# A change to a kernel

A Trainium2 kernel in raw Bass. Each change is traced through the code before it is run; then its result is given, and at the end why.

## The inputs

From the reference program:

~~~python
kernel_name = 'mk_adj_seq_d4_adj_r2_19ef88'
~~~

The reference program's inputs, by name, type and shape:

~~~text
x: float32 [128, 128, 256]
adj: float32 [128, 128, 128]
L0_gnn_Wq: float32 [256, 256]
L0_gnn_bq: float32 [256]
L0_gnn_Wk: float32 [256, 256]
L0_gnn_bk: float32 [256]
L0_gnn_Wv: float32 [256, 256]
L0_gnn_bv: float32 [256]
L0_gnn_Wo: float32 [256, 256]
L0_gnn_bo: float32 [256]
L0_gnn_gamma: float32 [256]
L0_gnn_beta: float32 [256]
L1_gnn_fc_w: float32 [256, 256]
L1_gnn_fc_b: float32 [256]
L1_gnn_q_w: float32 [1, 256]
L1_gnn_q_b: float32 [1]
L1_gnn_k_w: float32 [1, 256]
L1_gnn_k_b: float32 [1]
L2_gnn_W_q: float32 [256, 256]
L2_gnn_b_q: float32 [256]
L2_gnn_W_k: float32 [256, 256]
L2_gnn_b_k: float32 [256]
L2_gnn_W_v: float32 [256, 256]
L2_gnn_b_v: float32 [256]
L2_gnn_w_g: float32 [512]
L2_gnn_b_g: float32 []
L3_gnn_W_fc: float32 [256, 256]
L3_gnn_b_fc: float32 [256]
L3_gnn_w_q: float32 [256, 1]
L3_gnn_b_q: float32 [1]
L3_gnn_w_k: float32 [256, 1]
L3_gnn_b_k: float32 [1]
~~~

## The kernel

This version passes the check below. Parts that the changes do not touch are left out, as marked.

~~~python
import concourse.bass as bass
from concourse import mybir
from contextlib import ExitStack
F32 = mybir.dt.float32
F32R = mybir.dt.float32r
ALU = mybir.AluOpType
ACT = mybir.ActivationFunctionType
AX = mybir.AxisListType
P = 128
GROUP = 2
HEADS, HEAD_DIM = 8, 32
HALF = 4
UNITS = GROUP * 2
KT = 2
# ... lines 15 to 57 stand in the diff
ALL_LAGS = [lag for engine in ENGINES for lag, *_ in ORDER[engine]]
FIRST_LAG, LAST_LAG = min(ALL_LAGS), max(ALL_LAGS)
OTHERS = [key for _, key in FILLS if key[0] not in ("scores", "again")]
BANK = {key: OTHER_BANKS[OTHERS.index(key) % len(OTHER_BANKS)] if key in OTHERS else SCORE_BANKS[0] for key in LAG}
# ... lines 62 to 64 left out
        self.no, self.odd = no, odd
    def wait_former(self, engine, semaphore, per_group, back):
        value = per_group * (self.no - back + 1)
        if not isinstance(value, int) or value > 0:
            engine.wait_ge(semaphore, value)
class Setup:
    def __init__(self, fills):
        self.place, self.before, self.count = {}, {}, [0] * BANKS
        held = {}
        for key, bank in fills:
# ... lines 75 to 80 left out
    def after(self, *key):
        return self.place[key][1]
class Turn:
    def __init__(self, t, odd, groups, base):
        self.t, self.odd, self.groups, self.base = t, odd, groups, base
# ... lines 86 to 88 left out
        for lag, name, where, n in ORDER[engine]:
            if self.holds(self.t, lag):
                yield name, where, n, Group(self.t - lag, (self.odd - lag) % 2)
    def after(self, G, *key):
        b = BANK[key]
        t = G.no + LAG[key]
        more = [ROUND[b].index(k) <= ROUND[b].index(key) for k in ROUND[b]]
        if not isinstance(t, int):
            return t * len(ROUND[b]) + (self.base[b] + sum(more) - sum(LAG[k] for k in ROUND[b]))
        return self.base[b] + sum(min(max(t - LAG[k] + m, 0), self.groups) for k, m in zip(ROUND[b], more))
# ... lines 99 to 107 left out
def build_kernel(nc, ins, out):
    GRAPHS, NODES, DIM = ins["x"].shape
    assert NODES == P and DIM == KT * P and GRAPHS % GROUP == 0
    GROUPS = GRAPHS // GROUP
    WIDE = DIM + 2
# ... lines 113 to 115 left out
    with ExitStack() as ctx:
        def sb(name, shape, dt=F32):
            return ctx.enter_context(nc.sbuf_tensor(name, shape, dt))
        def sem(name):
            return ctx.enter_context(nc.semaphore(name))
        ctx.enter_context(nc.allow_non_contiguous_dma(reason="weight columns, once"))
        banks = ctx.enter_context(nc.psum_tensor("banks", [P, BANKS, 512], F32))
        bank = [banks[:, b, :] for b in range(BANKS)]
        filled = [sem(f"filled{b}") for b in range(BANKS)]
# ... lines 125 to 128 left out
        x_2b = sb("x_2b", [P, 2, GROUP, DIM])
        x_3 = sb("x_3", [P, 2, GROUP, DIM])
        x_out = sb("x_out", [P, GROUP, DIM])
        adj = sb("adj", [P, 2, GROUP, P])
        adj_m = sb("adj_m", [P, 2, GROUP, P])
        adj_n = sb("adj_n", [P, 2, GROUP, P])
        adj_t = sb("adj_t", [P, 2, GROUP, P])
        adj_0 = sb("adj_0", [P, 2, GROUP, P])
        adj_2 = sb("adj_2", [P, 2, GROUP, P])
        penalty = {n: sb(f"penalty_{n}", [P, GROUP, P]) for n in "13"}
        weight_of = {"A": adj_0, "B": adj_2}
        xt_hi = {n: sb(f"xt_hi_{n}", [P, KT, GROUP * P], F32R) for n in "0123"}
        xt_lo = {n: sb(f"xt_lo_{n}", [P, KT, GROUP * P], F32R) for n in "0123"}
        qt = {s: sb(f"qt_{s}", [P, 2, KT, GROUP * P]) for s in "AB"}
        kt = {s: sb(f"kt_{s}", [P, 2, KT, GROUP * P]) for s in "AB"}
        v = {"A": sb("v_A", [P, 2, GROUP, DIM]), "B": sb("v_B", [P, 2, GROUP, WIDE])}
# ... lines 145 to 159 stand in the diff
        f_neg_max = {n: sb(f"f_neg_max_{n}", [P, GROUP]) for n in "13"}
# ... lines 161 to 164 left out
        rstd = sb("rstd", [P, GROUP])
# ... lines 166 to 174 stand in the diff
        SOURCE = {"q0": "L0_gnn_Wq", "k0": "L0_gnn_Wk", "v0": "L0_gnn_Wv", "o0": "L0_gnn_Wo", "f1": "L1_gnn_fc_w",
                  "q2": "L2_gnn_W_q", "k2": "L2_gnn_W_k", "v2": "L2_gnn_W_v", "f3": "L3_gnn_W_fc"}
# ... lines 177 to 180 left out
        bias_cols = {n: sb(f"bias_{n}", [P, KT]) for n in ("q0", "k0", "q2", "k2")}
# ... lines 182 to 185 left out
        soul_w = sb("soul_w", [P, KT, 2])
# ... lines 187 to 193 stand in the diff
        setup_act, setup_dve = sem("setup_act"), sem("setup_dve")
        xt_hi_ready = {n: sem(f"xt_hi_ready_{n}") for n in "0123"}
        xt_ready = {n: sem(f"xt_ready_{n}") for n in "0123"}
        qt_ready = {s: sem(f"qt_ready_{s}") for s in "AB"}
        kt_ready = {s: sem(f"kt_ready_{s}") for s in "AB"}
# ... lines 199 to 217 stand in the diff
        qk_ready = {n: sem(f"qk_ready_{n}") for n in "13"}
# ... lines 219 to 225 left out
        adjt_ready = sem("adjt_ready")
# ... lines 227 to 234 stand in the diff
            return ins[name].partition_broadcast(P)
        small = [(bias_cols["q0"][:, :], column("L0_gnn_bq")), (bias_cols["k0"][:, :], column("L0_gnn_bk")),
# ... lines 237 to 253 left out
        both = range(KT)
        ACT_STEPS = ([("hi", n, k) for n in TURNED for k in both] + [("w3_t", "", k) for k in both]
                     + [("hi", n, "all") for n in DIRECT] + [("hi", "soul", "all")]
# ... lines 257 to 264 stand in the diff
        SETUP_DONE = len(DVE_STEPS)
        setup_fills = []
        for i, key in enumerate(["t_q0", "t_k0", "t_v0", "t_o0", "t_f1", "t_f3", "qk1", "qk3", "c1", "c3", "out_bias"]):
# ... lines 268 to 280 left out
        def last_reader(key, g):
# ... lines 282 to 292 stand in the diff
                return v_ready[stream], V_PARTS[stream] * g + n + 1
            if name in ("q", "k"):
                return (qt_ready if name == "q" else kt_ready)[stream], KT * (g + 1)
            if name == "fc":
                return fp_ready[where], GROUP * g + n + 1
# ... lines 298 to 310 stand in the diff
                pe.wait_ge(*last_reader(former, g))
        def cols(n, width=P):
            return slice(n * width, (n + 1) * width)
# ... lines 314 to 333 left out
        def _(pool):
            pool.memset(ident[:, :], 0.0).then_inc(const_ready, 1)
            pool.wait_ge(const_ready, 1)
            pool.affine_select(out=ident[:, :], in_=ident[:, :], compare_op=ALU.not_equal, fill=1.0,
# ... lines 338 to 352 stand in the diff
            def make_penalty(layer, source, G):
                G.wait_former(pool, masked[layer], GROUP, 1)
                pool.wait_ge(adj_m_ready if source is adj_m else adj_n_ready, G.no + 1)
# ... lines 356 to 414 left out
        def _(act):
# ... lines 416 to 423 left out
            for k in range(KT):
                b = setup.bank("t_f3", k)
                act.wait_ge(filled[b], setup.after("t_f3", k))
                act.activation(w3_t[:, k, :], bank[b][:, 0:DIM], ACT.Copy
                               ).then_inc(setup_act, 1)
# ... lines 429 to 435 stand in the diff
                    act.wait_ge(filled[b], setup.after("qk" + n, k))
                    act.activation(w_hi["f" + n][:, k, DIM:WIDE], bank[b][:, 0:2], ACT.Copy, scale=-1.0
                                   ).then_inc(setup_act, 1)
            def turn(turn):
                for name, where, n, G in turn.steps("scalar"):
                    key = (name, where, n)
                    if key in BANK:
# ... lines 443 to 450 stand in the diff
                        act.wait_ge(filled[b], turn.after(G, *key))
# ... lines 452 to 459 stand in the diff
                                       ).then_inc(xt_hi_ready[where], 1)
                    elif name == "k":
# ... lines 462 to 491 left out
                    elif name == "turn_p":
                        act.wait_ge(filled[b], turn.after(G, *key))
                        act.activation(fpt[where][:, :, :].rearrange("p g n -> p (g n)"), bank[b][:, 0:GROUP * P],
# ... lines 495 to 502 stand in the diff
        def _(dve):
            def low_part(out_tile, src, hi_tile):
                return dve.tensor_tensor(out_tile, src, hi_tile.bitcast(F32), ALU.subtract)
            dve.wait_ge(raw_landed, 16 * len(RAW_ORDER))
            for n in TURNED:
                for k in range(KT):
                    b = setup.bank("t_" + n, k)
                    dve.wait_ge(setup_act, act_step["hi", n, k])
                    low_part(w_lo[n][:, k, 0:DIM], bank[b][:, 0:DIM], w_hi[n][:, k, 0:DIM]
                             ).then_inc(setup_dve, 1)
            for n in DIRECT:
                dve.wait_ge(setup_act, act_step["hi", n, "all"])
# ... lines 515 to 523 stand in the diff
                    dve.wait_ge(setup_act, act_step["hi", "qk" + n, k])
                    dve.scalar_tensor_tensor(w_lo["f" + n][:, k, DIM:WIDE], bank[b][:, 0:2], -1.0,
                                             w_hi["f" + n][:, k, DIM:WIDE].bitcast(F32), ALU.mult, ALU.subtract
                                             ).then_inc(setup_dve, 1)
            dve.memset(soul_b[:, 1:2], 0.0).then_inc(setup_dve, 1)
# ... lines 529 to 536 stand in the diff
                dve.tensor_tensor(qk_b[n][:, :], bank[b][:, 0:2], qk_b[n][:, :], ALU.add
                                  ).then_inc(setup_dve, 1)
                dve.wait_ge(setup_dve, dve_step["sum", n, ""])
                dve.tensor_scalar(qk_b[n][:, :], qk_b[n][:, :], -1.0, None, ALU.mult).then_inc(setup_dve, 1)
            b = setup.bank("out_bias", 0)
            dve.wait_ge(filled[b], setup.after("out_bias", 0))
# ... lines 543 to 549 stand in the diff
                b = BANK[key]
# ... lines 551 to 581 left out
            def turn(turn):
                for name, where, n, G in turn.steps("vector"):
# ... lines 584 to 586 left out
                    if name == "max":
                        dve.wait_ge(filled[SCORE_BANKS[0]], turn.after(G, "scores", where, 0))
                        dve.tensor_reduce(least[where][:, n, :], bank[SCORE_BANKS[n]].rearrange("p (u m) -> p u m", u=UNITS),
# ... lines 590 to 625 stand in the diff
                        else:
# ... lines 627 to 640 left out
                    elif name == "norm":
# ... lines 642 to 644 left out
                        for g in range(GROUP):
                            dve.wait_ge(centred, GROUP * G.no + g + 1)
                            x = x_1[:, G.odd, g, :]
# ... lines 648 to 657 stand in the diff
                        low_part(xt_lo[where][:, :, :].rearrange("p k n -> p (k n)"), bank[b][:, :],
# ... lines 659 to 666 left out
                    elif name == "mix":
# ... lines 668 to 681 stand in the diff
        @block.tensor
        def _(pe):
# ... lines 684 to 733 left out
            def row_group(r, n=HEAD_DIM):
                return slice(r * HEAD_DIM, r * HEAD_DIM + n)
            def scores(s, G, turn):
# ... lines 737 to 747 stand in the diff
                    g, half = divmod(u, 2)
                    for r in range(HALF):
                        last = pe.matmul(bank[SCORE_BANKS[r]][:, cols(u)], left[row_group(r), G.odd, half, cols(g)],
# ... lines 751 to 773 stand in the diff
            def use(s, G, to):
                pe.wait_ge(v_ready[s], V_PARTS[s] * (G.no + 1))
                pe.wait_ge(weighed[s], HALF * (G.no + 1))
                for u in range(UNITS):
                    g, half = divmod(u, 2)
                    for r in range(HALF):
                        head = (half * HALF + r) * HEAD_DIM
                        last = pe.matmul(to[row_group(r), cols(u)], v[s][:, G.odd, g, head:head + HEAD_DIM],
                                         weights[s][:, r, cols(u)], start=True, stop=True)
# ... lines 783 to 790 stand in the diff
                    key = (name, where, n)
# ... lines 792 to 803 left out
            def other(name, layer, n, G, to):
                if name == "use":
# ... lines 806 to 814 stand in the diff
# ... lines 815 to 843 left out
                if name == "out_proj":
                    pe.wait_ge(ot_lo_ready, G.no + 1)
                    return three_pass(to[:, 0:DIM],
# ... lines 847 to 856 stand in the diff
# ... lines 857 to 865 left out
                if name == "mix":
                    pe.wait_ge(fpt_ready[layer], G.no + 1)
                    for g in range(GROUP):
                        last = pe.matmul(to[:, cols(g, DIM)], fpt[layer][:, g, :], fp[layer][:, g, 0:DIM],
# ... lines 870 to 881 stand in the diff
# ... lines 882 to 902 left out
~~~

## The check

Each version is built for the chip and then run in the instruction-level simulator with its race detector on. The run must end, and the outputs must be finite and agree with the reference within bounds. A version can fail by a data race, a semaphore race, a deadlock, NaN or inf, wrong values, a read of memory that it has not written, or a refusal by the build. The simulator fills memory that was never written with NaN and refuses most reads of bytes that still belong to an earlier tile.

## Change 1, to the kernel above

~~~diff
--- before.py
+++ after.py
@@ -15,43 +15,38 @@
 BANKS = 8
 ADJ_MIN, ADJ_EPS, LN_EPS, PENALTY, SLOPE = 1e-8, 1e-9, 1e-5, 1e9, 0.01
 SCALE = 1.0 / float(HEAD_DIM) ** 0.5
+SLOTS = 8
 SCORE_BANKS = (0, 1, 2, 3)
 OTHER_BANKS = (4, 5, 6, 7)
-ORDER = {
-    "tensor": [
-        (4, "mask", "3", 0), (3, "scores", "B", 0), (1, "den", "A", 0), (1, "use", "A", 0), (0, "v", "0", 0),
-        (4, "turn_p", "3", 0), (0, "q", "0", 0), (4, "mix", "3", 0), (1, "out_proj", "0", 0), (2, "turn_x", "2", 0),
-        (3, "turn_max", "B", 0), (1, "out_proj", "0", 1), (3, "again", "B", 0), (3, "shift", "B", 0),
-        (0, "k", "0", 0), (2, "k", "2", 0), (2, "q", "2", 0), (1, "turn_x", "1", 0), (0, "scores", "A", 0),
-        (3, "den", "B", 0), (3, "use", "B", 0), (1, "fc", "1", 0), (1, "fc", "1", 1), (3, "turn_back", "2", 0),
-        (2, "v", "2", 0), (1, "mask", "1", 0), (0, "adj_t", "", 0), (3, "turn_x", "3", 0), (2, "v", "2", 1),
-        (0, "turn_max", "A", 0), (0, "again", "A", 0), (0, "shift", "A", 0), (3, "fc", "3", 0), (1, "turn_p", "1", 0),
-        (3, "fc", "3", 1), (2, "turn_rows", "2", 0), (1, "mix", "1", 0), (-1, "turn_x", "0", 0)],
-    "vector": [
-        (3, "heads", "B", 0), (0, "max", "A", 2), (0, "max", "A", 3), (1, "qk", "1", 0), (3, "turn_back", "2", 0),
-        (0, "max_parts", "A", 0), (1, "mask", "1", 0), (0, "turn_max", "A", 0), (3, "turn_x", "3", 0),
-        (2, "ac", "2", 0), (0, "weigh", "A", 0), (0, "weigh", "A", 1), (0, "weigh", "A", 2), (3, "qk", "3", 0),
-        (0, "weigh", "A", 3), (1, "mix", "1", 0), (-1, "turn_x", "0", 0), (3, "mask", "3", 0), (2, "max", "B", 0),
-        (2, "max", "B", 1), (0, "heads", "A", 0), (2, "max", "B", 2), (2, "max", "B", 3), (0, "split", "A", 0),
-        (2, "max_parts", "B", 0), (3, "mix", "3", 0), (0, "out_proj", "0", 0), (2, "turn_max", "B", 0),
-        (1, "turn_x", "2", 0), (0, "out_proj", "0", 1), (2, "weigh", "B", 0), (2, "weigh", "B", 1),
-        (0, "norm", "", 0), (2, "weigh", "B", 2), (2, "weigh", "B", 3), (0, "turn_x", "1", 0), (-1, "max", "A", 0),
-        (-1, "max", "A", 1)],
-    "scalar": [
-        (1, "fc", "1", 1), (2, "v", "2", 0), (3, "turn_x", "3", 0), (0, "adj_t", "", 0), (2, "v", "2", 1),
-        (1, "exp", "1", 0), (0, "soft", "A", 0), (0, "soft", "A", 1), (3, "fc", "3", 0), (1, "turn_p", "1", 0),
-        (0, "soft", "A", 2), (3, "fc", "3", 1), (0, "soft", "A", 3), (2, "turn_rows", "2", 0), (-1, "turn_x", "0", 0),
-        (3, "exp", "3", 0), (3, "turn_p", "3", 0), (0, "split", "A", 0), (-1, "v", "0", 0), (-1, "q", "0", 0),
-        (1, "turn_x", "2", 0), (2, "soft", "B", 0), (2, "soft", "B", 1), (2, "soft", "B", 2), (2, "soft", "B", 3),
-        (-1, "k", "0", 0), (1, "k", "2", 0), (1, "q", "2", 0), (0, "turn_x", "1", 0), (0, "fc", "1", 0)],
-    "gpsimd": [
-        (0, "bias", "0", 0), (1, "bias", "1", 0), (3, "bias", "3", 0), (1, "adj_n", "", 0), (2, "penalty", "3", 0),
-        (0, "rstd", "", 0), (1, "bias", "2", 0), (-1, "adj_m", "", 0), (1, "adj_2", "", 0), (0, "penalty", "1", 0)],
-    "sync": [
-        (-1, "load", "", 0), (4, "store", "", 0)],
-}
+def plan():
+    steps = [(-5, "load", "", 0), (0.0, "turn_x", "0", 0), (0.3, "bias", "0", 0), (0.2, "adj_t", "", 0),
+             (0.9, "k", "0", 0), (1.4, "q", "0", 0), (1.9, "v", "0", 0),
+             (7.0, "adj_m", "", 0), (9.4, "penalty", "1", 0), (8.7, "rstd", "", 0), (9.0, "norm", "", 0),
+             (9.6, "turn_x", "1", 0), (9.9, "bias", "1", 0), (10.5, "fc", "1", 0), (10.9, "fc", "1", 1),
+             (11.3, "qk", "1", 0), (11.8, "mask", "1", 0), (12.4, "exp", "1", 0), (13.2, "turn_p", "1", 0),
+             (13.9, "mix", "1", 0), (14.2, "adj_n", "", 0), (15.0, "adj_2", "", 0), (14.8, "turn_x", "2", 0),
+             (15.1, "bias", "2", 0), (15.7, "k", "2", 0), (16.2, "q", "2", 0),
+             (16.7, "v", "2", 0), (17.1, "v", "2", 1), (17.6, "ac", "2", 0), (18.0, "turn_rows", "2", 0),
+             (24.0, "penalty", "3", 0), (28.0, "turn_x", "3", 0), (28.3, "bias", "3", 0),
+             (28.9, "fc", "3", 0), (29.3, "fc", "3", 1), (29.7, "qk", "3", 0), (30.2, "mask", "3", 0),
+             (30.8, "exp", "3", 0), (31.6, "turn_p", "3", 0), (32.3, "mix", "3", 0), (33.1, "store", "", 0)]
+    for s, start in (("A", 2.6), ("B", 22.6)):
+        steps += [(start, "scores", s, 0), (start + 1.1, "max_parts", s, 0), (start + 1.15, "again", s, 0),
+                  (start + 1.5, "turn_max", s, 0), (start + 1.9, "shift", s, 0), (start + 3.0, "use", s, 0),
+                  (start + 3.3, "den", s, 0)]
+        for r in range(HALF):
+            steps += [(start + 0.3 + 0.18 * r, "max", s, r), (start + 2.0 + 0.14 * r, "soft", s, r),
+                      (start + 2.2 + 0.18 * r, "weigh", s, r)]
+    steps += [(6.6, "wide", "A", 0), (7.4, "split", "A", 0), (7.9, "out_proj", "0", 0), (8.2, "out_proj", "0", 1),
+              (26.6, "turn_den", "B", 0), (27.1, "turn_back", "2", 0)]
+    return steps
+LATER = {}
+def order(engine):
+    timed = [(at + LATER.get((engine, name, where), 0), name, where, n) for at, name, where, n in plan()]
+    return [(int(at // SLOTS), name, where, n) for at, name, where, n in sorted(timed, key=lambda step: step[0] % SLOTS)]
 ENGINES = ("tensor", "vector", "scalar", "gpsimd", "sync")
-FILL_NAMES = ("scores", "again", "turn_max", "use", "den", "adj_t", "turn_x", "k", "q", "v", "fc", "mask", "turn_p",
+ORDER = {engine: order(engine) for engine in ENGINES}
+FILL_NAMES = ("scores", "again", "turn_max", "use", "den", "wide", "turn_den", "adj_t", "turn_x", "k", "q", "v", "fc", "mask", "turn_p",
               "mix", "turn_rows", "out_proj", "turn_back")
 FILLS = [(lag, (name, where, n)) for lag, name, where, n in ORDER["tensor"] if name in FILL_NAMES]
 LAG = {key: lag for lag, key in FILLS}
@@ -145,15 +140,19 @@
         scratch = sb("scratch", [P, 5120])
         weights = {s: sb(f"weights_{s}", [P, HALF, UNITS * P]) for s in "AB"}
         least = {s: sb(f"least_{s}", [P, HALF, UNITS]) for s in "AB"}
-        least_parts = {s: sb(f"least_parts_{s}", [P, HALF, HEAD_DIM], F32R) for s in "AB"}
+        top = sb("top", [P, HALF, UNITS])
+        least_cols = {s: sb(f"least_cols_{s}", [P, HALF, HEAD_DIM]) for s in "AB"}
         least_rows = {s: sb(f"least_rows_{s}", [P, UNITS, P], F32R) for s in "AB"}
-        inv_den = {s: sb(f"inv_den_{s}", [P, GROUP * DIM]) for s in "AB"}
-        ot = {s: sb(f"ot_{s}", [P, GROUP, DIM]) for s in "AB"}
+        heads = {s: sb(f"heads_{s}", [P, GROUP, DIM]) for s in "AB"}
+        inv_den = sb("inv_den", [P, P])
+        den_rows = sb("den_rows", [P, P])
+        inv_head = sb("inv_head", [P, UNITS, HALF])
+        ot = sb("ot", [P, GROUP, DIM])
         ot_hi = sb("ot_hi", [P, GROUP, DIM], F32R)
         ot_lo = sb("ot_lo", [P, GROUP, DIM], F32R)
-        ac_sum = sb("ac_sum", [P, GROUP, 2])
-        ac_cols = sb("ac_cols", [P, GROUP, HALF, 2 * HEAD_DIM], F32R)
-        ac_rows = sb("ac_rows", [P, 2, GROUP * P], F32R)
+        ac = sb("ac", [P, 2, GROUP, 2])
+        c_cols = sb("c_cols", [P, HALF, HEAD_DIM])
+        c_rows = sb("c_rows", [P, P], F32R)
         fp = {n: sb(f"fp_{n}", [P, GROUP, WIDE]) for n in "13"}
         logits = {n: sb(f"logits_{n}", [P, GROUP, P]) for n in "13"}
         fpt = {n: sb(f"fpt_{n}", [P, GROUP, P]) for n in "13"}
@@ -166,9 +165,11 @@
         one, big, adj_eps, ln_eps, minus_half = (
             sb(name, [P, 1]) for name in ("one", "big", "adj_eps", "ln_eps", "minus_half"))
         ident = sb("ident", [P, P])
-        ones = sb("ones", [P, HEAD_DIM])
+        sums = sb("sums", [P, UNITS, HEAD_DIM])
+        spread = sb("spread", [P, UNITS, HALF, HEAD_DIM])
         minus = sb("minus", [P, P], F32R)
-        pick_all = sb("pick_all", [P, UNITS, HALF, 2])
+        minus_row = sb("minus_row", [P, GROUP, P], F32R)
+        pick_all = sb("pick_all", [P, UNITS, HALF])
         pick = sb("pick", [P, UNITS])
         w_hi = {n: sb(f"w_hi_{n}", [P, KT, WIDE], F32R) for n in ("q0", "k0", "v0", "o0", "f1", "q2", "k2", "v2", "f3")}
         w_lo = {n: sb(f"w_lo_{n}", [P, KT, WIDE], F32R) for n in w_hi}
@@ -187,7 +188,7 @@
         soul_b = sb("soul_b", [P, 2])
         rows = {n: sb(f"row_{n}", [P, DIM]) for n in ("gamma", "beta", "b1", "b2", "b3")}
         out_bias = sb("out_bias", [P, DIM])
-        CONSTANTS = 14
+        CONSTANTS = 20
         x_landed, adj_landed, stored = sem("x_landed"), sem("adj_landed"), sem("stored")
         raw_landed, small_landed = sem("raw_landed"), sem("small_landed")
         const_ready = sem("const_ready")
@@ -199,19 +200,20 @@
         v_ready = {s: sem(f"v_ready_{s}") for s in "AB"}
         V_PARTS = {"A": 1, "B": GROUP}
         maxed = {s: sem(f"maxed_{s}") for s in "AB"}
-        least_hi_ready = {s: sem(f"least_hi_ready_{s}") for s in "AB"}
+        topped = sem("topped")
         least_ready = {s: sem(f"least_ready_{s}") for s in "AB"}
         rows_ready = {s: sem(f"rows_ready_{s}") for s in "AB"}
         exped = {s: sem(f"exped_{s}") for s in "AB"}
         weighed = {s: sem(f"weighed_{s}") for s in "AB"}
-        inverted = {s: sem(f"inverted_{s}") for s in "AB"}
-        ot_ready = {s: sem(f"ot_ready_{s}") for s in "AB"}
+        heads_ready = {s: sem(f"heads_ready_{s}") for s in "AB"}
+        inverted, den_rows_ready, head_inverted = sem("inverted"), sem("den_rows_ready"), sem("head_inverted")
+        ot_ready = sem("ot_ready")
         ot_hi_ready, ot_lo_ready = sem("ot_hi_ready"), sem("ot_lo_ready")
         summed, stats_ready, moments_ready = sem("summed"), sem("stats_ready"), sem("moments_ready")
         var_ready, rstd_ready = sem("var_ready"), sem("rstd_ready")
         centred, x1_ready = sem("centred"), sem("x1_ready")
         x2_ready = sem("x2_ready")
-        x3_ready = sem("x3_ready")
+        x3_scaled, x3_ready = sem("x3_scaled"), sem("x3_ready")
         x_biased = {n: sem(f"x_biased_{n}") for n in "0123"}
         out_ready = sem("out_ready")
         fp_ready = {n: sem(f"fp_ready_{n}") for n in "13"}
@@ -227,8 +229,7 @@
         adj_m_ready, adj_n_ready = sem("adj_m_ready"), sem("adj_n_ready")
         one_minus = {n: sem(f"one_minus_{n}") for n in "13"}
         penalty_ready = {n: sem(f"penalty_ready_{n}") for n in "13"}
-        ac_summed, ac_hi_ready, ac_ready, ac_rows_ready = (
-            sem("ac_summed"), sem("ac_hi_ready"), sem("ac_ready"), sem("ac_rows_ready"))
+        ac_ready, c_cols_ready, c_rows_ready = sem("ac_ready"), sem("c_cols_ready"), sem("c_rows_ready")
         def column(name):
             return ins[name].rearrange("(k p) -> p k", p=P)
         def row(name):
@@ -257,8 +258,9 @@
                      + [("hi", "qk" + n, k) for n in "13" for k in both])
         DVE_STEPS = ([("lo", n, k) for n in TURNED for k in both] + [("lo", n, "all") for n in DIRECT]
                      + [("lo", "soul", "all")] + [("lo", "qk" + n, k) for n in "13" for k in both]
-                     + [("zero", "", ""), ("scale", "q0", ""), ("scale", "q2", ""), ("scale", "soul_b", ""),
-                        ("sum", "1", ""), ("neg", "1", ""), ("sum", "3", ""), ("neg", "3", ""), ("out_bias", "", ""), ("pick", "", "")])
+                     + [("zero", "", ""), ("scale", "q0", ""), ("scale", "q2", ""),
+                        ("sum", "1", ""), ("neg", "1", ""), ("sum", "3", ""), ("neg", "3", ""), ("out_bias", "", ""), ("pick", "", ""),
+                        ("minus_row", "", "")])
         STREAM = {"0": "A", "2": "B"}
         act_step = {key: i + 1 for i, key in enumerate(ACT_STEPS)}
         dve_step = {key: i + 1 for i, key in enumerate(DVE_STEPS)}
@@ -282,11 +284,15 @@
             name, where, n = key
             stream = STREAM.get(where)
             if name in ("scores", "again"):
-                return (maxed if name == "scores" else exped)[where], HALF * (g + 1)
+                return (maxed if name == "scores" else weighed)[where], HALF * (g + 1)
             if name == "turn_max":
-                return rows_ready[where], g + 1
-            if name in ("use", "den"):
-                return (ot_ready if name == "use" else inverted)[where], g + 1
+                return rows_ready[where], UNITS * (g + 1)
+            if name == "use":
+                return heads_ready[where], g + 1
+            if name == "den":
+                return (inverted if where == "A" else den_rows_ready), g + 1
+            if name in ("wide", "turn_den"):
+                return (ot_ready if name == "wide" else head_inverted), g + 1
             if name == "adj_t":
                 return adjt_ready, g + 1
             if name == "v":
@@ -298,13 +304,13 @@
             if name == "out_proj":
                 return summed, GROUP * g + n + 1
             if name == "turn_back":
-                return x3_ready, g + 1
+                return x3_scaled, g + 1
             if name == "mask":
                 return masked[where], GROUP * (g + 1)
             if name == "mix":
                 return (x2_ready if where == "1" else out_ready), GROUP * (g + 1)
             return {"turn_x": xt_ready.get(where), "turn_p": fpt_ready.get(where),
-                    "turn_rows": ac_rows_ready}[name], g + 1
+                    "turn_rows": c_rows_ready}[name], g + 1
         def wait_drained(pe, turn, G, *key):
             former, g = turn.former(G, *key)
             if former is not None:
@@ -338,15 +344,22 @@
                                base=0, pattern=[[-1, P]], channel_multiplier=1).then_inc(const_ready, 1)
             for tile, value in ((one, 1.0), (big, PENALTY), (adj_eps, ADJ_EPS), (ln_eps, LN_EPS), (minus_half, -0.5)):
                 pool.memset(tile[:, :], value).then_inc(const_ready, 1)
-            pool.memset(ac_cols[:, :, :, :].bitcast(F32), 1.0).then_inc(const_ready, 1)
+            pool.memset(c_cols[:, :, :], 0.0).then_inc(const_ready, 1)
             for s in "AB":
-                pool.memset(least_parts[s][:, :, :].bitcast(F32), 0.0).then_inc(const_ready, 1)
-            pool.memset(ones[:, :], 1.0).then_inc(const_ready, 1)
+                pool.memset(least_cols[s][:, :, :], 0.0).then_inc(const_ready, 1)
             pool.memset(minus[:, :].bitcast(F32), -1.0).then_inc(const_ready, 1)
-            pool.memset(pick_all[:, :, :, :], 0.0).then_inc(const_ready, 1)
-            pool.wait_ge(const_ready, CONSTANTS - 1)
-            pool.affine_select(out=pick_all[:, :, :, :], in_=pick_all[:, :, :, :], compare_op=ALU.not_equal, fill=1.0,
-                               base=0, pattern=[[-1, UNITS], [-HEAD_DIM, HALF], [-UNITS, 2]], channel_multiplier=1
+            pool.memset(pick_all[:, :, :], 0.0).then_inc(const_ready, 1)
+            pool.memset(spread[:, :, :, :], 0.0).then_inc(const_ready, 1)
+            pool.memset(sums[:, :, :], 0.0).then_inc(const_ready, 1)
+            pool.wait_ge(const_ready, CONSTANTS - 6)
+            part = HEAD_DIM // UNITS
+            for u in range(UNITS):
+                pool.memset(sums[:, u, u * part:(u + 1) * part], 1.0).then_inc(const_ready, 1)
+            pool.affine_select(out=spread[:, :, :, :], in_=spread[:, :, :, :], compare_op=ALU.not_equal, fill=1.0,
+                               base=0, pattern=[[-part, UNITS], [-HEAD_DIM, HALF], [0, HEAD_DIM]], channel_multiplier=1
+                               ).then_inc(const_ready, 1)
+            pool.affine_select(out=pick_all[:, :, :], in_=pick_all[:, :, :], compare_op=ALU.not_equal, fill=1.0,
+                               base=0, pattern=[[-1, UNITS], [-HEAD_DIM, HALF]], channel_multiplier=1
                                ).then_inc(const_ready, 1)
             def everywhere(cell, shape=(P, GROUP, P)):
                 return cell[:, :].unsqueeze(2).broadcast_to(list(shape))
@@ -429,7 +442,7 @@
             for n in DIRECT:
                 act.activation(w_hi[n][:, :, 0:DIM], raw[n], ACT.Copy).then_inc(setup_act, 1)
             act.wait_ge(small_landed, SMALL_DONE)
-            act.activation(w_hi["v2"][:, :, DIM:WIDE], soul_w[:, :, :], ACT.Copy, scale=-1.0).then_inc(setup_act, 1)
+            act.activation(w_hi["v2"][:, :, DIM:WIDE], soul_w[:, :, :], ACT.Copy).then_inc(setup_act, 1)
             for n in "13":
                 for k in range(KT):
                     b = setup.bank("qk" + n, k)
@@ -443,8 +456,29 @@
                         b = BANK[key]
                     if name == "soft":
                         act.wait_ge(filled[SCORE_BANKS[0]], turn.after(G, "again", where, 0))
-                        act.activation(weights[where][:, n, :], bank[SCORE_BANKS[n]][:, :], ACT.Exp, scale=-1.0
-                                       ).then_inc(exped[where], 1)
+                        to = bank[SCORE_BANKS[n]]
+                        if where == "A":
+                            act.activation(to[:, :], to[:, :], ACT.Exp, scale=-1.0).then_inc(exped["A"], 1)
+                        else:
+                            act.wait_ge(ac_ready, G.no + 1)
+                            for g in range(GROUP):
+                                last = act.activation(to[:, cols(g, 2 * P)], to[:, cols(g, 2 * P)], ACT.Exp,
+                                                      bias=ac[:, G.odd, g, 1:2], scale=-1.0)
+                            last.then_inc(exped["B"], 1)
+                    elif name == "turn_max":
+                        act.wait_ge(filled[b], turn.after(G, *key))
+                        for u in range(UNITS):
+                            act.activation(least_rows[where][:, u, :], bank[b][:, 0:P], ACT.Copy,
+                                           scale=pick[:, u:u + 1]).then_inc(rows_ready[where], 1)
+                    elif name == "use":
+                        if where == "A":
+                            G.wait_former(act, ot_ready, 1, 1)
+                        act.wait_ge(filled[b], turn.after(G, *key))
+                        act.activation(heads[where][:, :, :].rearrange("p g d -> p (g d)"), bank[b][:, :], ACT.Copy
+                                       ).then_inc(heads_ready[where], 1)
+                    elif name == "den":
+                        act.wait_ge(filled[b], turn.after(G, *key))
+                        act.activation(den_rows[:, :], bank[b][:, 0:P], ACT.Copy).then_inc(den_rows_ready, 1)
                     elif name == "adj_t":
                         G.wait_former(act, adj0_ready, 1, 2)
                         G.wait_former(act, adj2_ready, 1, 2)
@@ -452,8 +486,8 @@
                         act.activation(adj_t[:, G.odd, :, :].rearrange("p g m -> p (g m)"), bank[b][:, 0:GROUP * P],
                                        ACT.Copy).then_inc(adjt_ready, 1)
                     elif name == "split":
-                        act.wait_ge(ot_ready["A"], G.no + 1)
-                        act.activation(ot_hi[:, :, :], ot["A"][:, :, :], ACT.Copy).then_inc(ot_hi_ready, 1)
+                        act.wait_ge(ot_ready, G.no + 1)
+                        act.activation(ot_hi[:, :, :], ot[:, :, :], ACT.Copy).then_inc(ot_hi_ready, 1)
                     elif name == "turn_x":
                         act.wait_ge(filled[b], turn.after(G, *key))
                         act.activation(xt_hi[where][:, :, :].rearrange("p k n -> p (k n)"), bank[b][:, :], ACT.Copy
@@ -495,8 +529,7 @@
                                        ACT.Copy).then_inc(fpt_ready[where], 1)
                     elif name == "turn_rows":
                         act.wait_ge(filled[b], turn.after(G, *key))
-                        act.activation(ac_rows[:, :, :].rearrange("p r n -> p (r n)"), bank[b][:, :], ACT.Copy
-                                       ).then_inc(ac_rows_ready, 1)
+                        act.activation(c_rows[:, :], bank[b][:, 0:P], ACT.Copy).then_inc(c_rows_ready, 1)
             act.wait_ge(setup_dve, SETUP_DONE)
             run(act, turn)
         @block.vector
@@ -515,9 +548,7 @@
                 low_part(w_lo[n][:, :, 0:DIM], raw[n], w_hi[n][:, :, 0:DIM]).then_inc(setup_dve, 1)
             dve.wait_ge(small_landed, SMALL_DONE)
             dve.wait_ge(setup_act, act_step["hi", "soul", "all"])
-            dve.scalar_tensor_tensor(w_lo["v2"][:, :, DIM:WIDE], soul_w[:, :, :], -1.0,
-                                     w_hi["v2"][:, :, DIM:WIDE].bitcast(F32), ALU.mult, ALU.subtract
-                                     ).then_inc(setup_dve, 1)
+            low_part(w_lo["v2"][:, :, DIM:WIDE], soul_w[:, :, :], w_hi["v2"][:, :, DIM:WIDE]).then_inc(setup_dve, 1)
             for n in "13":
                 for k in range(KT):
                     b = setup.bank("qk" + n, k)
@@ -529,8 +560,6 @@
             for n in ("q0", "q2"):
                 dve.tensor_scalar(bias_cols[n][:, :], bias_cols[n][:, :], -SCALE, None, ALU.mult
                                   ).then_inc(setup_dve, 1)
-            dve.wait_ge(setup_dve, dve_step["zero", "", ""])
-            dve.tensor_scalar(soul_b[:, :], soul_b[:, :], -1.0, None, ALU.mult).then_inc(setup_dve, 1)
             for n in "13":
                 b = setup.bank("c" + n, 0)
                 dve.wait_ge(filled[b], setup.after("c" + n, 0))
@@ -543,7 +572,10 @@
             dve.tensor_tensor(out_bias[:, :], bank[b][:, 0:DIM], out_bias[:, :], ALU.add
                               ).then_inc(setup_dve, 1)
             dve.wait_ge(const_ready, CONSTANTS)
-            dve.tensor_reduce(pick[:, :], pick_all[:, :, :, :].rearrange("p j r c -> p j (r c)"), axis=AX.X, op=ALU.add
+            dve.tensor_reduce(pick[:, :], pick_all[:, :, :], axis=AX.X, op=ALU.add).then_inc(setup_dve, 1)
+            dve.wait_ge(setup_dve, dve_step["pick", "", ""])
+            dve.tensor_tensor(minus_row[:, :, :], pick[:, 0:GROUP].unsqueeze(2).broadcast_to([P, GROUP, P]),
+                              minus[:, :].bitcast(F32).unsqueeze(1).broadcast_to([P, GROUP, P]), ALU.mult
                               ).then_inc(setup_dve, 1)
             def mask(layer, G, turn):
                 key = ("mask", layer, 0)
@@ -590,36 +622,44 @@
                                           axis=AX.X, op=ALU.min).then_inc(maxed[where], 1)
                     elif name == "max_parts":
                         dve.wait_ge(maxed[where], HALF * (G.no + 1))
-                        dve.tensor_copy(least_parts[where][:, :, 0:UNITS], least[where][:, :, :]
-                                        ).then_inc(least_hi_ready[where], 1)
-                        dve.wait_ge(least_hi_ready[where], G.no + 1)
-                        low_part(least_parts[where][:, :, UNITS:2 * UNITS], least[where][:, :, :],
-                                 least_parts[where][:, :, 0:UNITS]).then_inc(least_ready[where], 1)
-                    elif name == "turn_max":
-                        dve.wait_ge(filled[b], turn.after(G, *key))
-                        dve.tensor_tensor(least_rows[where][:, :, :],
-                                          bank[b][:, 0:P].unsqueeze(1).broadcast_to([P, UNITS, P]),
-                                          pick[:, :].unsqueeze(2).broadcast_to([P, UNITS, P]), ALU.mult
-                                          ).then_inc(rows_ready[where], 1)
+                        if where == "A":
+                            dve.tensor_copy(least_cols["A"][:, :, 0:UNITS], least["A"][:, :, :]
+                                            ).then_inc(least_ready["A"], 1)
+                        else:
+                            dve.wait_ge(ac_ready, G.no + 1)
+                            a = ac[:, G.odd, :, 0:1].unsqueeze(1).broadcast_to([P, HALF, GROUP, 2])
+                            dve.tensor_tensor(top[:, :, :].rearrange("p r (g h) -> p r g h", g=GROUP), a,
+                                              least["B"][:, :, :].rearrange("p r (g h) -> p r g h", g=GROUP),
+                                              ALU.subtract).then_inc(topped, 1)
+                            dve.wait_ge(topped, G.no + 1)
+                            dve.tensor_tensor(least_cols["B"][:, :, 0:UNITS].rearrange("p r (g h) -> p r g h", g=GROUP),
+                                              a, top[:, :, :].rearrange("p r (g h) -> p r g h", g=GROUP),
+                                              ALU.subtract).then_inc(least_ready["B"], 1)
                     elif name == "weigh":
                         if n == 0:
                             dve.wait_ge(adj0_ready if where == "A" else adj2_ready, G.no + 1)
                         dve.wait_ge(exped[where], HALF * G.no + n + 1)
-                        w = weights[where][:, n, :].rearrange("p (g h n) -> p g h n", g=GROUP, h=2)
-                        dve.tensor_tensor(w, w, weight_of[where][:, G.odd, :, :].unsqueeze(2).broadcast_to(
-                            [P, GROUP, 2, P]), ALU.mult).then_inc(weighed[where], 1)
-                    elif name == "heads":
-                        b = BANK["den", where, 0]
-                        dve.wait_ge(filled[b], turn.after(G, "den", where, 0))
-                        dve.reciprocal(inv_den[where][:, :], bank[b]).then_inc(inverted[where], 1)
-                        b = BANK["use", where, 0]
-                        dve.wait_ge(filled[b], turn.after(G, "use", where, 0))
-                        dve.wait_ge(inverted[where], G.no + 1)
-                        dve.tensor_tensor(ot[where][:, :, :].rearrange("p g d -> p (g d)"), bank[b], inv_den[where][:, :],
-                                          ALU.mult).then_inc(ot_ready[where], 1)
+                        units = "p (g h n) -> p g h n"
+                        dve.tensor_tensor(weights[where][:, n, :].rearrange(units, g=GROUP, h=2),
+                                          bank[SCORE_BANKS[n]].rearrange(units, g=GROUP, h=2),
+                                          weight_of[where][:, G.odd, :, :].unsqueeze(2).broadcast_to(
+                                              [P, GROUP, 2, P]), ALU.mult).then_inc(weighed[where], 1)
+                    elif name == "den":
+                        dve.wait_ge(filled[b], turn.after(G, *key))
+                        dve.reciprocal(inv_den[:, :], bank[b][:, 0:P]).then_inc(inverted, 1)
+                    elif name == "wide":
+                        dve.wait_ge(heads_ready["A"], G.no + 1)
+                        dve.wait_ge(filled[b], turn.after(G, *key))
+                        dve.tensor_tensor(ot[:, :, :].rearrange("p g d -> p (g d)"), bank[b],
+                                          heads["A"][:, :, :].rearrange("p g d -> p (g d)"), ALU.mult
+                                          ).then_inc(ot_ready, 1)
+                    elif name == "turn_den":
+                        dve.wait_ge(filled[b], turn.after(G, *key))
+                        dve.reciprocal(inv_head[:, :, :], bank[b][:, 0:P].rearrange(
+                            "p (r u e) -> p u r e", r=HALF, u=UNITS)[:, :, :, 0]).then_inc(head_inverted, 1)
                     elif name == "split":
                         dve.wait_ge(ot_hi_ready, G.no + 1)
-                        low_part(ot_lo[:, :, :], ot["A"][:, :, :], ot_hi[:, :, :]).then_inc(ot_lo_ready, 1)
+                        low_part(ot_lo[:, :, :], ot[:, :, :], ot_hi[:, :, :]).then_inc(ot_lo_ready, 1)
                     elif name == "out_proj":
                         if n == 0:
                             dve.wait_ge(x_biased["0"], G.no + 1)
@@ -648,10 +688,15 @@
                             dve.scalar_tensor_tensor(x, x, rstd[:, g:g + 1], rows["beta"][:, :], ALU.mult, ALU.add
                                                      ).then_inc(x1_ready, 1)
                     elif name == "turn_back":
+                        dve.wait_ge(head_inverted, G.no + 1)
+                        dve.wait_ge(filled[b], turn.after(G, *key))
+                        dve.tensor_tensor(x_3[:, G.odd, :, :].rearrange("p g (h r d) -> p (g h) r d", h=2, r=HALF),
+                                          bank[b].rearrange("p (u r d) -> p u r d", u=UNITS, r=HALF),
+                                          inv_head[:, :, :].unsqueeze(3).broadcast_to([P, UNITS, HALF, HEAD_DIM]),
+                                          ALU.mult).then_inc(x3_scaled, 1)
+                        dve.wait_ge(x3_scaled, G.no + 1)
                         dve.wait_ge(x_biased["2"], G.no + 1)
-                        dve.wait_ge(filled[b], turn.after(G, *key))
-                        dve.tensor_tensor(x_3[:, G.odd, :, :].rearrange("p g d -> p (g d)"), bank[b],
-                                          x_2b[:, G.odd, :, :].rearrange("p g d -> p (g d)"), ALU.add
+                        dve.tensor_tensor(x_3[:, G.odd, :, :], x_3[:, G.odd, :, :], x_2b[:, G.odd, :, :], ALU.add
                                           ).then_inc(x3_ready, 1)
                     elif name == "turn_x":
                         dve.wait_ge(xt_hi_ready[where], G.no + 1)
@@ -668,14 +713,12 @@
                         residual(where, G, turn)
                     elif name == "ac":
                         dve.wait_ge(v_ready["B"], GROUP * (G.no + 1))
-                        dve.tensor_tensor(ac_sum[:, :, :], v["B"][:, G.odd, :, DIM:WIDE],
+                        dve.tensor_tensor(ac[:, G.odd, :, :], v["B"][:, G.odd, :, DIM:WIDE],
                                           soul_b[:, :].unsqueeze(1).broadcast_to([P, GROUP, 2]), ALU.add
-                                          ).then_inc(ac_summed, 1)
-                        dve.wait_ge(ac_summed, G.no + 1)
-                        each = ac_sum[:, :, :].unsqueeze(2).broadcast_to([P, GROUP, HALF, 2])
-                        dve.tensor_copy(ac_cols[:, :, :, 0:6:5], each).then_inc(ac_hi_ready, 1)
-                        dve.wait_ge(ac_hi_ready, G.no + 1)
-                        low_part(ac_cols[:, :, :, 2:8:5], each, ac_cols[:, :, :, 0:6:5]).then_inc(ac_ready, 1)
+                                          ).then_inc(ac_ready, 1)
+                        dve.wait_ge(ac_ready, G.no + 1)
+                        dve.tensor_copy(c_cols[:, :, 0:GROUP], ac[:, G.odd, :, 1].unsqueeze(1).broadcast_to(
+                            [P, HALF, GROUP])).then_inc(c_cols_ready, 1)
             dve.wait_ge(setup_dve, SETUP_DONE)
             dve.wait_ge(const_ready, CONSTANTS)
             run(dve, turn)
@@ -737,11 +780,11 @@
                 pe.wait_ge(qt_ready[s], KT * (G.no + 1))
                 pe.wait_ge(kt_ready[s], KT * (G.no + 1))
                 if s == "B":
-                    pe.wait_ge(ac_rows_ready, G.no + 1)
+                    pe.wait_ge(c_rows_ready, G.no + 1)
                 wait_drained(pe, turn, G, "scores", s, 0)
                 last = products(s, G, qt[s], kt[s])
                 if s == "B":
-                    last = outer_terms(G, 0, 1)
+                    last = column_terms()
                 last.then_inc(filled[SCORE_BANKS[0]], 1)
             def products(s, G, left, right):
                 for u in range(UNITS):
@@ -751,23 +794,22 @@
                                          right[row_group(r), G.odd, half, cols(g)], start=(u == 0), stop=False,
                                          skip_group_check=True)
                 return last
-            def outer_terms(G, left, right):
+            def column_terms():
                 for g in range(GROUP):
                     for r in range(HALF):
-                        last = pe.matmul(bank[SCORE_BANKS[r]][:, cols(g, 2 * P)], ac_rows[row_group(r, 4), left, cols(g)],
-                                         ac_rows[row_group(r, 4), right, cols(g)].unsqueeze(1).broadcast_to([4, 2, P]),
+                        part = row_group(r, GROUP)
+                        last = pe.matmul(bank[SCORE_BANKS[r]][:, cols(g, 2 * P)], minus_row[part, g, :],
+                                         c_rows[part, :].unsqueeze(1).broadcast_to([GROUP, 2, P]),
                                          start=False, stop=False, skip_group_check=True)
                 return last
             def again(s, G, turn):
                 wait_drained(pe, turn, G, "again", s, 0)
                 products(s, G, kt[s], qt[s])
-                if s == "B":
-                    outer_terms(G, 1, 0)
             def shift(s, G):
-                pe.wait_ge(rows_ready[s], G.no + 1)
+                pe.wait_ge(rows_ready[s], UNITS * (G.no + 1))
                 for r in range(HALF):
-                    part = row_group(r, 2 * UNITS)
-                    last = pe.matmul(bank[SCORE_BANKS[r]], minus[part, :],
+                    part = row_group(r, UNITS)
+                    last = pe.matmul(bank[SCORE_BANKS[r]][:, :], minus[part, :],
                                      least_rows[s][part, :, :].rearrange("p u n -> p (u n)"),
                                      start=False, stop=True, skip_group_check=True)
                 last.then_inc(filled[SCORE_BANKS[0]], 1)
@@ -783,8 +825,15 @@
                 return last
             def den(s, G, to):
                 pe.wait_ge(weighed[s], HALF * (G.no + 1))
-                for r in range(HALF):
-                    last = pe.matmul(to[row_group(r), :], ones[:, :], weights[s][:, r, :], start=True, stop=True)
+                for u in range(UNITS):
+                    for r in range(HALF):
+                        last = pe.matmul(to[row_group(r), 0:P], sums[:, u, :], weights[s][:, r, cols(u)],
+                                         start=(u == 0), stop=(u == UNITS - 1), skip_group_check=True)
+                return last
+            def wide(to):
+                for u in range(UNITS):
+                    last = pe.matmul(to[:, cols(u)], spread[:, u, :, :].rearrange("p r d -> p (r d)"), inv_den[:, :],
+                                     start=True, stop=True)
                 return last
             def turn(turn):
                 for name, where, n, G in turn.steps("tensor"):
@@ -806,9 +855,15 @@
                     return use(layer, G, to)
                 if name == "den":
                     return den(layer, G, to)
+                if name == "wide":
+                    pe.wait_ge(inverted, G.no + 1)
+                    return wide(to)
+                if name == "turn_den":
+                    pe.wait_ge(den_rows_ready, G.no + 1)
+                    return pe.transpose(to[:, 0:P], den_rows[:, :], ident[:, :])
                 if name == "turn_max":
                     pe.wait_ge(least_ready[layer], G.no + 1)
-                    return pe.transpose(to[:, 0:P], least_parts[layer][:, :, :].rearrange("p r c -> p (r c)").bitcast(F32),
+                    return pe.transpose(to[:, 0:P], least_cols[layer][:, :, :].rearrange("p r c -> p (r c)"),
                                         ident[:, :])
                 if name == "adj_t":
                     pe.wait_ge(adj_landed, 16 * (G.no + 1))
@@ -847,10 +902,10 @@
                                       lambda k: ot_hi[:, n, cols(k)], lambda k: ot_lo[:, n, cols(k)],
                                       lambda k: w_hi["o0"][:, k, 0:DIM], lambda k: w_lo["o0"][:, k, 0:DIM])
                 if name == "turn_back":
-                    pe.wait_ge(ot_ready["B"], G.no + 1)
+                    pe.wait_ge(heads_ready["B"], G.no + 1)
                     for g in range(GROUP):
                         for k in range(KT):
-                            last = pe.transpose(to[:, cols(g * KT + k)], ot["B"][:, g, cols(k)], ident[:, :])
+                            last = pe.transpose(to[:, cols(g * KT + k)], heads["B"][:, g, cols(k)], ident[:, :])
                     return last
                 if name == "mask":
                     pe.wait_ge(qk_ready[layer], G.no + 1)
@@ -870,12 +925,8 @@
                                          start=True, stop=True)
                     return last
                 assert name == "turn_rows"
-                pe.wait_ge(ac_ready, G.no + 1)
-                for side in range(2):
-                    for g in range(GROUP):
-                        last = pe.transpose(to[:, cols(side * GROUP + g)],
-                                            ac_cols[:, g, :, side:2 * HEAD_DIM:2].rearrange("p h c -> p (h c)").bitcast(F32), ident[:, :])
-                return last
+                pe.wait_ge(c_cols_ready, G.no + 1)
+                return pe.transpose(to[:, 0:P], c_cols[:, :, :].rearrange("p r c -> p (r c)"), ident[:, :])
             pe.wait_ge(setup_dve, SETUP_DONE)
             pe.wait_ge(const_ready, CONSTANTS)
             run(pe, turn)
~~~

### Trace

1. The hunks in order.
 - Constants: `ORDER` becomes `order(engine)` over a single `plan()` with `SLOTS = 8`; `FILL_NAMES` gains `wide` and `turn_den`.
 - SBUF: new `top`, `least_cols`, `heads`, `den_rows`, `inv_head`, `ac`, `c_cols`, `c_rows`, `sums`, `spread`, `minus_row`; `inv_den` and `ot` lose their stream index; `CONSTANTS = 20`.
 - Semaphores: `topped`, `heads_ready`, single `inverted`, `den_rows_ready`, `head_inverted`, `ot_ready`, `x3_scaled`, `c_cols_ready`, `c_rows_ready`.
 - `DVE_STEPS`: `soul_b` scaling goes, `minus_row` comes.
 - `last_reader`: new drains for again, turn_max, use, den, wide, turn_den, turn_back, turn_rows.
 - Pool: new memsets and selects.
 - ACT: soul sign, in-place exp in PSUM, `turn_max`, `use`, `den`, `turn_rows`.
 - DVE: `max_parts`, `weigh`, `den`, `wide`, `turn_den`, `turn_back`, `ac`.
 - PE: `column_terms`, `shift` on 4 rows, `den`, `wide`, `turn_den`, `turn_back`, `turn_rows`.

2. Does `CONSTANTS = 20` match? Ident gives 2, five cells 7, `c_cols` 8, two `least_cols` 10, `minus` 11, `pick_all` 12, `spread` 13, `sums` 14. `pool.wait_ge(const_ready, CONSTANTS - 6)` waits for 14. Four `sums` slices reach 18, two selects 20. It matches.

3. Space, in bytes per partition. Removed: 4096 + 4096 + 1024 + 16 + 2048 + 2048 + 128 + 128 = 13584. Added: 64 + 1024 + 4096 + 512 + 512 + 64 + 2048 + 32 + 512 + 512 + 512 + 2048 + 1024 + 64 = 13024. The total shrinks.

4. Setup steps. After the lows come zero, scale q0, scale q2, sum/neg twice, out_bias, pick, minus_row. The code emits the same sequence, and `dve.wait_ge(setup_dve, dve_step["pick", "", ""])` precedes the read of `pick`. PE and ACT wait for `SETUP_DONE` before their turns.

5. Is the B softmax still the same function? The score bank holds -qk. `minus_row[32r+g, g, :]` is -1 and `c_rows[32r+g]` is c for graph g, so the sum is -qk - c. `top` is a - least, and `least_cols` is a - top. After `shift` the transposed bank holds -qk + top - a, and `Exp` with scale -1 and bias c gives exp(qk + a + c - top). The rounded float32r shift is common to all keys of a query and cancels with the denominator. Values hold.

6. Denominator layout. `sums[:, u, 8u:8u+8]` is 1, so rows 32r+8u of the den output hold the sum for unit u, head r. First matmuls with `start=(u == 0)` run once per quadrant r, and the Trainium skill's PSUM page says the clear covers only the quadrants written, so the four quadrants do not disturb each other. `spread` is 1 where p = 8u + 32r, so `wide` copies that row to 32 rows. `turn_den` picks `[:, :, :, 0]` at r*32 + u*8. Correct for both streams.

7. Score banks and order. Modulo 8: shift B 0.5, soft B 0.6 to 1.02, weigh B 0.8 to 1.34, scores A 2.6, again A 3.75, weigh A up to 5.34, scores B 6.6, again B 7.75. `again` of B has lag 2 and `shift` lag 3, but no other fill of bank 0 lies between them, so the ordinal in `turn.after` stays right. `weigh` n waits for exped n+1, while ACT moves on to another bank; no collision there.

8. Reuse of single buffers. `c_cols` of G+1 is written after `v_ready["B"]` of G+1, whose PE fill (0.7, lag 2) follows `turn_rows` of G (2.0, lag 2) one turn earlier. `c_rows` of G+1 comes after the PE has done scores B of G. `heads["A"]` is guarded by `G.wait_former(act, ot_ready, 1, 1)`. `inv_head` is reread only before `dve.wait_ge(x3_scaled, G.no + 1)`. These close.

9. Which steps does each engine now receive? `order(engine)` returns every step of `plan()`, with `LATER` empty, and the printed `steps` loop `for lag, name, where, n in ORDER[engine]` filters only by `holds(self.t, lag)`. Previously ACT had no `den` at all and DVE had none under that name. Most branches are safe because only one engine acts on the name, or the engines form a chain as in `turn_x`. The question is whether some name is handled by two engines without a chain. The guard lines just before DVE's first branch are left out; ACT's print only `if key in BANK: b = BANK[key]`.

10. The name is `den`. ACT: `elif name == "den":` then `act.activation(den_rows[:, :], bank[b][:, 0:P], ACT.Copy).then_inc(den_rows_ready, 1)`. DVE: `elif name == "den":` then `dve.reciprocal(inv_den[:, :], bank[b][:, 0:P]).then_inc(inverted, 1)`. Neither tests `where`, while `last_reader` says `(inverted if where == "A" else den_rows_ready), g + 1`, as if A belonged to DVE and B to ACT. `plan()` yields ("den", "A") at 5.9 and ("den", "B") at 25.9, so ACT handles both.

11. Counting `den_rows_ready`. With several groups, turn 0 has den A(0): ACT raises it to 1. Turns 1 and 2 raise it to 2 and 3. Turn 3 has den B(0) at 1.9 and turn_den B(0) at 2.6. PE issues den B(0), then `pe.wait_ge(den_rows_ready, G.no + 1)` with G.no = 0 asks for 1, already met by den A(0). The transpose then reads `den_rows` while ACT's copy of den B(0) waits for `filled` and writes the same bytes. Nothing orders them. With only one group the count is already 1 from den A(0), so the same holds. In middle turns there are two increments per group, while the wait still asks for G+1.

12. Does a bank drain stop PE between den B(0) and turn_den B(0)? If `turn_den` shared den's bank, its drain would ask `den_rows_ready` for g+1 = 1, also met. PE steps modulo 8 between them are v-free: turn_rows 2.0, scores A 2.6 (equal residue or close), which wait for `c_cols_ready`, qt and kt, none raised after ACT's copy of den. No closing line exists.

13. The other side: den A. ACT and DVE both wait for the same `filled[b]` and both read the same 128 columns of one bank, on all quadrants. The PSUM page counts ACT and DVE reads of one bank and quadrant at the same time as a collision. The later refill's drain asks for `inverted`, which DVE raises, not ACT, so that wait does not cover ACT's read of the bank. `wide` likewise waits for `inverted` at G+1; once B denominators also raise it, from turn 3 on, it can read `inv_den` before DVE writes it.

14. Could this end as deadlock or a semaphore race first? Counts are too high, never too low, so no wait starves. The increments of `inverted` come from one in-order engine, DVE, and those of `den_rows_ready` from another, ACT. Values would be stale too, but the unordered accesses are met with the detector on.

15. Ranking: the unordered write and read of `den_rows` at B(0), and the ACT/DVE access to the den bank already in turn 0, are both conflicts of the same class, and the first follows from printed waits on every schedule. The forecast is a data race.

Verdict before the run: it fails with a data race (chance of passing: 10 in 100).

### Result

The version failed with a data race.

~~~text
PsumBankConflict: PSUM bank conflict (core 0): Activation READ(banks) and the earlier DVE READ(banks) both use PSUM bank 7, partitions 0-31, and nothing orders them: the earlier instruction is DVE instruction #40 and engine Activation is only synchronized with DVE instructions through #39.
Prior Instruction I-1820 : DVE Reciprocal wait:S[filled7]>=4 out=[dt.float32@inv_den_set:[[128, 128], [1, 128]]] in=[dt.float32@banks_set+3584:[[4096, 128], [1, 128]]]  update:S[inverted]++1
Current Instruction I-707 : ACT Activation wait:S[filled7]>=4 out=[dt.float32@den_rows_set:[[128, 128], [1, 128]]] in=[dt.float32@banks_set+3584:[[4096, 128], [1, 128]], 0, 1, 0] func=ActivationFunctionType.Copy  update:S[den_rows_ready]++1
~~~

## Trying a fix

Steps 10 and 13 found this: I-1820 is the DVE reciprocal into `inv_den`, I-707 the ACT copy into `den_rows`; both wait for `filled7` at 4 and read bank 7. Each `den` branch needs its own stream, as `last_reader` assigns them: A to DVE, B to ACT.

~~~diff
--- before.py
+++ after.py
@@ -477,5 +477,5 @@
                         act.activation(heads[where][:, :, :].rearrange("p g d -> p (g d)"), bank[b][:, :], ACT.Copy
                                        ).then_inc(heads_ready[where], 1)
-                    elif name == "den":
+                    elif name == "den" and where == "B":
                         act.wait_ge(filled[b], turn.after(G, *key))
                         act.activation(den_rows[:, :], bank[b][:, 0:P], ACT.Copy).then_inc(den_rows_ready, 1)
@@ -645,5 +645,5 @@
                                           weight_of[where][:, G.odd, :, :].unsqueeze(2).broadcast_to(
                                               [P, GROUP, 2, P]), ALU.mult).then_inc(weighed[where], 1)
-                    elif name == "den":
+                    elif name == "den" and where == "A":
                         dve.wait_ge(filled[b], turn.after(G, *key))
                         dve.reciprocal(inv_den[:, :], bank[b][:, 0:P]).then_inc(inverted, 1)
~~~

Each `den` fill then has one reader. `inverted` rises once per group for A and `den_rows_ready` once for B, which matches `last_reader`, `wide` and `turn_den`. A skipped step falls through branches that test other names, so nothing else should run. No space or constant changes. The remaining risk is a second fault behind this one, for instance a reuse or wait in left-out lines that the new order no longer covers. A pass is the likelier end. Chance of passing: 80 in 100.

The patched version passed the check.

The run confirms that the patched version passes; it was not run on a chip. The patch cures the fault: A's bank is left to DVE and B's to ACT, with no wait added. It gives up only duplicate reads whose results no step needs, and keeps the shared `plan()`. The two branch tests were not tried apart. That a skipped `den` falls through harmlessly rests in part on left-out lines. No further place shows.

## Why change 1 failed

The rule comes from the skill's PSUM page: ScalarE and VectorE must not be in one bank and quadrant at once, read against read included.

Before the change, the `den` bank had one reader: DVE's `heads` branch with its reciprocal. ACT's list held no `den`, so no test of `where` was needed.

A chip could be harmed too. The same semaphore value releases both reads, and the page gives `PSUM_COLLISION`, status 1004 and mostly wrong data when they overlap (not run there).

The trace in hindsight. The forecast was right. Step 10 decided it, and step 13 named the reported pair.

Step 12 is false in "PE steps modulo 8 between them are v-free: turn_rows 2.0, scores A 2.6". `fc` "1" 0 at 10.5 falls at 2.5, between them, and `v` "0" at 1.9 has the same nominal residue as den B. Its "No closing line exists" was therefore not shown from a full list.

Step 15 puts `den_rows` at B(0), a turn 3 event, ahead of the turn 0 bank access. The message reports the bank conflict.

The result settles the bank conflict. The `den_rows` overwrite and the early `wide` were not reported. The patched version has neither, since `inverted` is raised only for `den` A and `den_rows_ready` only for `den` B, once per group each. Step 9 rested partly on guard lines left out.

To carry over. When separate per-engine step lists are replaced by one list given to all engines, check for each name which engines have a branch for it. Where a key such as `where` decides which engine drains the bank, check that the branches test that key too. A branch that only indexes its semaphore by the key, on an engine that serves every value of it, needs no such test.
